# A change to a kernel

A Trainium2 kernel in raw Bass. Each change is traced through the code before it is run; then its result is given, and at the end why.

## The inputs

From the reference program:

~~~python
kernel_name = 'mk_sandwich_d1_jaxref_r8_3e604d'
~~~

The reference program's inputs, by name, type and shape:

~~~text
L0_attn_x: float32 [16, 512, 128]
L0_attn_Wr: float32 [128, 128]
L0_attn_Wk: float32 [128, 128]
L0_attn_Wv: float32 [128, 128]
L0_attn_Wo: float32 [128, 128]
L0_attn_r_mu: float32 [128]
L0_attn_k_mu: float32 [128]
L0_attn_v_mu: float32 [128]
L0_attn_w: float32 [128]
L0_attn_u: float32 [128]
L0_ffn_gate_W: float32 [8, 128]
L0_ffn_w1_e: float32 [8, 128, 512]
L0_ffn_w3_e: float32 [8, 128, 512]
L0_ffn_w2_e: float32 [8, 512, 128]
L0_ffn_w1_s: float32 [8, 128, 64]
L0_ffn_w3_s: float32 [8, 128, 64]
L0_ffn_w2_s: float32 [8, 64, 128]
~~~

## The kernel

This version passes the check below. Parts that the changes do not touch are left out, as marked.

~~~python
from contextlib import ExitStack
import concourse.bass as bass
from concourse import mybir
F32 = mybir.dt.float32
F32R = mybir.dt.float32r
BF16 = mybir.dt.bfloat16
I32 = mybir.dt.int32
ALU = mybir.AluOpType
ACT = mybir.ActivationFunctionType
AX_X = mybir.AxisListType.X
P = 128
EPS = 1e-5
LOWEST = -3.0e38
CONSTS = 21
def wait(eng, sem, value):
    if isinstance(value, int) and value <= 0:
        return
    eng.wait_ge(sem, value)
class Own:
    def __init__(self, eng, sem, per, step, passed=None):
        self.eng, self.sem, self.per, self.base, self.n, self.passed = eng, sem, per, step * per, 0, passed
    def did(self, ins):
        self.n += 1
        ins.then_inc(self.sem, 1)
    def settle(self):
        self.eng.wait_ge(self.sem, self.base + self.n)
        if self.passed is not None:
            self.eng.sem_inc(self.passed, 1)
    def end(self):
        assert self.n == self.per, (self.n, self.per)
def pipeline(eng, count, skew, step, turn=2, new_turn=lambda: None):
    first, last = skew + skew % 2 + 2, count - count % 2
    last -= (last - first) % turn
    for t in range(first):
        step(t, t % turn, t // turn)
    with eng.Fori(0, (last - first) // turn) as i:
        new_turn()
        for n in range(first, first + turn):
            step(turn * i + n, n % turn, i + n // turn)
    new_turn()
    for t in range(last, count + skew):
        step(t, t % turn, t // turn)
def within(t, count):
    return not isinstance(t, int) or 0 <= t < count
def wait_turns(eng, sems, amount, n, at):
    if isinstance(n, int):
        wait(eng, sems[at], amount * (n // len(sems)))
    else:
        eng.wait_ge(sems[at], amount // len(sems) * (n - at))
def build(nc, x_d, Wr_d, Wk_d, Wv_d, Wo_d, rmu_d, kmu_d, vmu_d, w_d, u_d,
          gate_d, w1_d, w3_d, w2_d, w1s_d, w3s_d, w2s_d, out_d):
    NB, T, D = x_d.shape
    E, _, F = w1_d.shape
    NS, _, FS = w1s_d.shape
    J = T // P
    C = F // P
    SEL = 2
    TOK = NB * T
    GROUPS = [(0, 1), (1, 4)] + [(b, b + 4) for b in range(4, NB, 4)]
    SPLITS = 2 * E + 2
    assert D == P and NS * FS == F and NB % 2 == 0 and T == F == 512
    REGION = TOK + P
    SLOTS = SEL * TOK // P + E
    ROWS = E * REGION + E * P
    XW = D + 2
    NOWHERE = float(4 * TOK)
    x_t = x_d.rearrange("b (j p) d -> b p j d", p=P)
    out_t = out_d.rearrange("b (j p) d -> b p j d", p=P)
    xs_d = nc.dram_tensor("xs_rows", [ROWS, XW], F32, kind="Internal").ap()
    ys_d = nc.dram_tensor("ys_rows", [SEL * TOK, D], F32, kind="Internal").ap()
    ys_t = ys_d.rearrange("(b j p k) d -> b p j (k d)", p=P, j=J, k=SEL)
    xfT_d = nc.dram_tensor("xfT_batches", [NB * P, T], F32, kind="Internal").ap()
    with ExitStack() as ctx:
        def sb(name, shape, dt=F32):
            return ctx.enter_context(nc.sbuf_tensor(name, shape, dt))
        def sem(name):
            return ctx.enter_context(nc.semaphore(name))
        def sem2(name):
            return [sem(name + "_even"), sem(name + "_odd")]
        bank = [ctx.enter_context(nc.psum_tensor(f"bank{n}", [P, 512], F32)) for n in range(8)]
        w13h = sb("w13h", [P, E, 2, F], F32R)
# ... lines 82 to 151 left out
        pickedg = sb("pickedg", [P, SEL * J, E])
        gsum = sb("gsum", [P, SEL, J])
        zsum = sb("zsum", [P, J])
        zinv = sb("zinv", [P, J])
        nextrow_i = sb("nextrow_i", [P, E], I32)
        region0 = sb("region0", [P, E])
        tcount = sb("tcount", [P, E])
        tedge = sb("tedge", [P, E, TOK // P])
        tnum = sb("tnum", [P, E])
        tend = sb("tend", [P, E])
        tjump = sb("tjump", [P, E])
        one8 = sb("one8", [P, E])
        slotno = sb("slotno", [P, SLOTS])
        edge0 = sb("edge0", [P, TOK // P])
        past = sb("past", [P, E, SLOTS])
        pastj = sb("pastj", [P, E, SLOTS])
        slot_n = sb("slot_n", [P, SLOTS])
        slot_r = sb("slot_r", [P, SLOTS])
        slot_e = sb("slot_e", [P, SLOTS])
        slot_ne = sb("slot_ne", [P, SLOTS])
        slot_ei = sb("slot_ei", [P, SLOTS], I32)
        slot_row = sb("slot_row", [P, SLOTS], I32)
        xs = sb("xs", [P, 4, XW])
        xsTh = sb("xsTh", [P, 2, P], F32R)
        xsTl = sb("xsTl", [P, 2, P], F32R)
        sg = xT[:, 0, 0:F]
        h = ek
        hT = th
        ys = sb("ys", [P, 2, D])
        yrow = sb("yrow", [P, 4], I32)
        fxT = xfT
        fxTh, fxTl = w13h[:, 0, :, :], w13l[:, 0, :, :]
        fsg = ek
        fh = enk
        y2 = w2[:, 0:4, :, :].rearrange("p (q n) c d -> p q (n c d)", q=2).rearrange("p q (j n) -> p q j n", j=J)
        acc, acc2, fn = xn, ekcnt[:, :, :].rearrange("p q (j d) -> p q j d", d=D), xT[:, 0, 0:J * D].rearrange("p (j d) -> p j d", d=D)
        res = y
        consts, consts0 = sem("consts"), sem("consts0")
        w_small, w_big = sem("w_small"), sem("w_big")
        turned, setup_act, setup_dve = sem("turned"), sem("setup_act"), sem("setup_dve")
        x_in, w13_in = [sem(f"x_in{n}") for n in range(len(GROUPS))], [sem(f"w13_in{n}") for n in range(5)]
        xfT_out, scattered, residual_done = sem2("xfT_out"), sem2("scattered"), sem("residual_done")
        hi_ready, lo_ready = sem("hi_ready"), sem("lo_ready")
        ln1_stats, ln1_rstd = sem("ln1_stats"), sem("ln1_rstd")
        ln3_stats, ln3_rstd = sem("ln3_stats"), sem("ln3_rstd")
        ln2_stats, ln2_rstd = sem("ln2_stats"), sem("ln2_rstd")
        xn_ready, xT_psum, xT_ready = sem("xn_ready"), sem("xT_psum"), sem("xT_ready")
        rk_psum, v_psum, exps_ready = sem("rk_psum"), sem("v_psum"), sem("exps_ready")
        ekcnt_ready, y_ready, attn_psum, an_ready = sem("ekcnt_ready"), sem("y_ready"), sem("attn_psum"), sem("an_ready")
        xf_ready, xfT_psum, xfT_ready = sem("xf_ready"), sem("xfT_psum"), sem("xfT_ready")
        logits_psum, ldiff_ready, expl_ready = sem("logits_psum"), sem("ldiff_ready"), sem("expl_ready")
        both_ready, rank_psum, idx_ready = sem("both_ready"), sem("rank_psum"), sem("idx_ready")
        pads_ready, table_ready = sem("pads_ready"), sem("table_ready")
        padded, padded_unused = sem("padded"), sem("padded_unused")
        xs_in, ys_out = [sem(f"xs_in{n}") for n in range(4)], sem2("ys_out")
        xsT_psum, xsTh_ready, xsT_ready = sem("xsT_psum"), sem("xsTh_ready"), sem("xsT_ready")
        g_psum, u_psum, silu_ready, h_ready = sem("g_psum"), sem("u_psum"), sem("silu_ready"), sem("h_ready")
        hT_psum, hT_ready, y_psum, ys_ready = sem("hT_psum"), sem("hT_ready"), sem("y_psum"), sem("ys_ready")
        yrow_ready = sem("yrow_ready")
        f_in, y2_in, out_done = sem2("f_in"), sem2("y2_in"), sem2("out_done")
        fxTh_ready, fxT_ready = sem("fxTh_ready"), sem("fxT_ready")
        fgu_psum, fsilu, fh_ready = sem("fgu_psum"), sem("fsilu"), sem("fh_ready")
        down_done, shared_used = sem("down_done"), sem("shared_used")
        fstats, frstd, fn_ready, res_ready = sem("fstats"), sem("frstd"), sem("fn_ready"), sem("res_ready")
        own = {k: sem("own_" + k) for k in ("stats1", "ln3", "mix", "ln2", "route", "place", "table", "pool1", "pool3", "pool2",
                                            "acc", "fln", "poolf")}
        act_passed, pool_passed, dve_passed = sem("act_passed"), sem("pool_passed"), sem("dve_passed")
        block = ctx.enter_context(nc.Block())
        ps_xT, ps_xfT, ps_r, ps_k, ps_attn, ps_small = (bank[n] for n in (0, 1, 2, 3, 6, 7))
        ps_v = (bank[4], bank[5])
        ps_logits = ps_small[:, 0:J * E]
        ps_rank = ps_small[:, J * E:2 * J * E]
        ps_total = ps_small[:, 2 * J * E:2 * J * E + E]
        ps_xsT, ps_g, ps_u, ps_hT, ps_y = (bank[n] for n in (0, 1, 2, 3, 4))
        ps_fg, ps_fu, ps_sh = bank[0:2], bank[2:4], bank[4:6]
        def xcols(b):
            v = x_all[:, b, :] if isinstance(b, int) else x_all[:, bass.ds(b, 1), :].rearrange("p a n -> p (a n)")
            return v.rearrange("p (j d) -> p j d", d=D)
        def weight(n):
            half = E // 2
            raw_w = stage[:, n // half % 2, n % half, :]
            if n >= 2 * E:
                return sh_h[:, n - 2 * E, :], sh_l[:, n - 2 * E, :], raw_w
            return w13h[:, n % E, n // E, :], w13l[:, n % E, n // E, :], raw_w
        def first_groups(t):
            return {0: [1], 1: [2, 3], 2: [4]}.get(t, []) if isinstance(t, int) else []
        def splits(t):
            return {1: range(0, E), 2: range(E, 2 * E), 3: range(2 * E, SPLITS)}.get(t, ()) if isinstance(t, int) else ()
        def group_of(b):
            return sum(b >= end for _, end in GROUPS)
        @block.sync
        def _(sp):
            for n, wd in enumerate((Wr_d, Wk_d, Wv_d, Wo_d)):
                sp.dma_start(raw[:, n, :], wd).then_inc(w_small, 16)
            sp.dma_start(xcols(0), x_t[0]).then_inc(x_in[0], 16)
            sp.dma_start(gate_raw[:, :], gate_d).then_inc(w_small, 16)
            for n, vd in enumerate((rmu_d, kmu_d, vmu_d)):
                sp.dma_start(mu[:, n:n + 1], vd.rearrange("(d a) -> d a", a=1)).then_inc(w_small, 16)
            sp.dma_start(wvec[:, :], w_d.rearrange("(d a) -> d a", a=1)).then_inc(w_small, 16)
            sp.dma_start(uvec[:, :], u_d.rearrange("(d a) -> d a", a=1)).then_inc(w_small, 16)
            def load_x(g):
                for b in range(*GROUPS[g]):
                    sp.dma_start(xcols(b), x_t[b]).then_inc(x_in[g], 16)
            def load_w13(n):
                wait(sp, lo_ready, E // 2 * (n - 1))
                if n == 4:
                    for k, wd in enumerate((w1s_d, w3s_d)):
                        sp.dma_start(stage[:, n % 2, k, :].rearrange("p (n f) -> p n f", f=FS), wd.rearrange("n d f -> d n f"))\
                          .then_inc(w13_in[n], 16)
                else:
                    some = slice(n % 2 * (E // 2), (n % 2 + 1) * (E // 2))
                    sp.dma_start(stage[:, n % 2, :, :], (w3_d if n // 2 else w1_d)[some].rearrange("e d f -> d e f"))\
                      .then_inc(w13_in[n], 16)
            for load, n in ((load_x, 1), (load_w13, 0), (load_w13, 1), (load_x, 2), (load_x, 3),
                            (load_w13, 2), (load_x, 4), (load_w13, 3), (load_w13, 4)):
                load(n)
            sp.wait_ge(lo_ready, SPLITS)
            sp.dma_start(w2[:, :, :, :], w2_d.rearrange("e (c f) d -> f e c d", f=P)).then_inc(w_big, 16)
            sp.dma_start(w2s[:, :, :], w2s_d.rearrange("n f d -> (n f) d").rearrange("(c f) d -> f c d", f=P))\
              .then_inc(w_big, 16)
            def mix(t, par, half):
                c = t - 5
                if within(c, NB):
                    sp.wait_ge(xfT_ready, c + 1)
                    sp.dma_start(xfT_d[c * P:(c + 1) * P, :] if isinstance(c, int) else xfT_d[bass.ds(c * P, P), :],
                                 xfT[:, 1 - par, :]).then_inc(xfT_out[1 - par], 16)
            pipeline(sp, NB, 5, mix)
            sp.wait_ge(pads_ready, 1)
            for e in range(E):
                row = sp.value_load(nextrow_i[0:1, e:e + 1], min_val=0, max_val=E * REGION - P)
                sp.dma_start(xs_d[bass.ds(row, P), :], zrow[:, :]).then_inc(padded, 16)
            sp.wait_ge(table_ready, 1)
            for q in range(2):
                sp.wait_ge(scattered[q], NB // 2 * SEL * J * 16)
            sp.wait_ge(padded, E * 16)
            sp.wait_ge(padded_unused, 16)
            def load_slot(k, at, turn):
                if within(k, SLOTS):
                    wait(sp, xsT_psum, k - 3)
                    wait(sp, yrow_ready, k - 3)
                    row = sp.value_load(slot_row[0:1, k:k + 1] if isinstance(k, int) else slot_row[0:1, bass.ds(k, 1)],
                                        min_val=0, max_val=ROWS - P)
                    sp.dma_start(xs[:, at, :], xs_d[bass.ds(row, P), :]).then_inc(xs_in[at], 16)
            pipeline(sp, SLOTS, 4, load_slot, turn=4)
            for q in range(2):
                sp.wait_ge(xfT_out[q], NB // 2 * 16)
            def carry(n, par, half):
                if within(n, NB):
                    wait(sp, fxT_ready, n - 1)
                    sp.dma_start(fxT[:, par, :], xfT_d[n * P:(n + 1) * P, :] if isinstance(n, int)
                                 else xfT_d[bass.ds(n * P, P), :]).then_inc(f_in[par], 16)
                if isinstance(n, int) and n == 1:
                    for q in range(2):
                        sp.wait_ge(ys_out[q], SLOTS // 2 * 16)
                b = n - 1
                if within(b, NB):
                    wait(sp, shared_used, b - 1)
                    src = ys_t[b] if isinstance(b, int) else ys_t[bass.ds(b, 1)].rearrange("a p j d -> p (a j) d")
                    sp.dma_start(y2[:, 1 - par, :, :], src).then_inc(y2_in[1 - par], 16)
                o = n - 4
                if within(o, NB):
                    sp.wait_ge(res_ready, o + 1)
                    dst = out_t[o] if isinstance(o, int) else out_t[bass.ds(o, 1)].rearrange("a p j d -> p (a j) d")
                    sp.dma_start(dst, res[:, par, :].rearrange("p (j d) -> p j d", d=D)).then_inc(out_done[par], 16)
            pipeline(sp, NB, 4, carry)
            for q in range(2):
                sp.wait_ge(out_done[q], NB // 2 * 16)
        @block.gpsimd
        def _(pool):
            g = nc.gpsimd
            g.memset(ident[:, :], 0.0).then_inc(consts0, 1)
            g.memset(upper[:, :], 0.0).then_inc(consts0, 1)
            n = 0
            def const(ins):
                nonlocal n
                n += 1
                ins.then_inc(consts, 1)
            def numbers(out, pattern, base=0, per_partition=0):
                const(g.iota(out, pattern=pattern, base=base, channel_multiplier=per_partition,
                             allow_small_or_imprecise_dtypes=True))
            for tile, value in ((ones[:, :], 1.0), (zrow[:, 0:D], 0.0), (zrow[:, D:D + 1], NOWHERE),
                                (zrow[:, D + 1:XW], 0.0), (mhalf[:, :], -0.5), (one8[:, :], 1.0),
                                (xT[:, 0, 0:2], 0.0), (xT[:, 1, 0:2], 0.0), (Aprev[:, 0:2], 0.0), (Bprev[:, 0:2], 0.0),
                                (cnt[:, 0:1], 0.0)):
                const(g.memset(tile, value))
            numbers(first[:, :, :], [[0, J], [-1, E]], base=E)
            numbers(cnt[:, 1:T], [[1, T - 1]])
            numbers(nextrow[:, :], [[REGION, E]])
            numbers(region0[:, :], [[REGION, E]])
            numbers(slotno[:, :], [[1, SLOTS]])
            numbers(edge0[:, :], [[P, TOK // P]])
            for q in range(2):
                numbers(xf[:, q, :, D], [[2 * P, J]], base=2 * T * (q - 2), per_partition=2)
            pool.wait_ge(consts0, 2)
            const(g.affine_select(out=ident[:, :], in_=ident[:, :], compare_op=ALU.not_equal, fill=1.0, base=0,
                                  pattern=[[-1, P]], channel_multiplier=1))
            const(g.affine_select(out=upper[:, :], in_=upper[:, :], compare_op=ALU.is_ge, fill=1.0, base=0,
                                  pattern=[[-1, P]], channel_multiplier=1))
            assert n == CONSTS
            pool.wait_ge(consts, CONSTS)
            pool.dma_start(xs_d[E * REGION:ROWS, :].rearrange("(a p) d -> p a d", p=P),
                           zrow[:, :].rearrange("p (a d) -> p a d", a=1).to_broadcast([P, E, XW])).then_inc(padded_unused, 16)
            def rsqrt(me, stats_sem, count, ve, nm, rs, nb, done, width):
                pool.wait_ge(stats_sem, count)
                pool.sem_inc(pool_passed, 1)
                me.did(g.tensor_tensor(rs, ve, mhalf[:, 0:width], ALU.pow))
                me.settle()
                g.tensor_tensor(nb, nm, rs, ALU.mult).then_inc(done, 1)
                me.end()
            def rsqrt1(g):
                tiles = slice(GROUPS[g][0] * J, GROUPS[g][1] * J)
                rsqrt(Own(pool, own["pool1"], 1, g, pool_passed), ln1_stats, g + 1,
                      veps1[:, tiles], nmean1[:, tiles], rstd1[:, tiles], nbias1[:, tiles], ln1_rstd,
                      tiles.stop - tiles.start)
            rsqrt1(0)
            def step(t, par, half):
                m, b, r, c, d = t - 2, t - 3, t - 4, t - 5, t - 6
                def scatter(k, q):
                    for j in range(J):
                        pool.indirect_dma_start(
                            xs_d[:, :], bass.IndirectOffsetOnAxis(ap=idx[:, q, k * J + j:k * J + j + 1], axis=0),
                            xf[:, q, j, :], None).then_inc(scattered[q], 16)
                if within(d, NB):
                    scatter(1, par)
                if within(r, NB):
                    rsqrt(Own(pool, own["pool3"], 1, r, pool_passed), ln3_stats, r + 1,
                          veps3[:, par, :], nmean3[:, par, :], rstd3[:, par, :], nbias3[:, par, :], ln3_rstd, J)
                if within(b, NB):
                    rsqrt(Own(pool, own["pool2"], 1, b, pool_passed), ln2_stats, b + 1,
                          veps2[:, :], nmean2[:, :], rstd2[:, :], nbias2[:, :], ln2_rstd, J)
                for group in first_groups(t):
                    rsqrt1(group)
                if within(m, NB):
                    pool.wait_ge(exps_ready, m + 1)
                    pool.sem_inc(pool_passed, 1)
                    wait(pool, y_ready, m - 1)
                    pool.sem_inc(pool_passed, 1)
                    g.tensor_tensor(ekcnt[:, par, :], ek[:, par, :], cnt[:, :], ALU.mult).then_inc(ekcnt_ready, 1)
                if within(c, NB):
                    pool.wait_ge(idx_ready, c + 1)
                    pool.sem_inc(pool_passed, 1)
                    scatter(0, 1 - par)
            pipeline(pool, NB, 6, step)
            def spread(k, at, turn):
                pool.wait_ge(ys_ready, k + 1)
                pool.sem_inc(pool_passed, 1)
                pool.indirect_dma_start(ys_d[:, :], bass.IndirectOffsetOnAxis(ap=yrow[:, at:at + 1], axis=0),
                                        ys[:, at % 2, :], None, bounds_check=SEL * TOK - 1, oob_is_err=False)\
                    .then_inc(ys_out[at % 2], 16)
            pipeline(pool, SLOTS, 0, spread, turn=4)
            def last_norm(b, par, half):
                if within(b, NB):
                    rsqrt(Own(pool, own["poolf"], 1, b, pool_passed), fstats, b + 1,
                          veps2[:, :], nmean2[:, :], rstd2[:, :], nbias2[:, :], frstd, J)
            pipeline(pool, NB, 0, last_norm)
        @block.scalar
        def _(act):
            s = nc.scalar
            act.wait_ge(w_small, 160)
            s.activation(eu[:, :], uvec[:, :], ACT.Exp).then_inc(setup_act, 1)
            act.wait_ge(setup_dve, 2)
            s.activation(decay[:, :], wfull[:, :], ACT.Exp, scale=-1.0).then_inc(setup_act, 1)
            s.activation(grow[:, :], wfull[:, :], ACT.Exp).then_inc(setup_act, 1)
            act.wait_ge(consts, CONSTS)
            def tiles_of(small, b):
                return small[:, b * J:(b + 1) * J] if isinstance(b, int) else small[:, bass.ds(b * J, J)]
            def norm(dst, src, rs, nb):
                for j in range(J):
                    last = s.activation(dst(j), src[:, j, :], ACT.Identity, bias=nb[:, j:j + 1], scale=rs[:, j:j + 1])
                return last
            def step(t, par, half):
                a, m, b, r, c = t - 1, t - 2, t - 3, t - 4, t - 5
                q = 1 - par
                if within(c, NB):
                    wait(act, logits_psum, c - 1)
                    wait_turns(act, xfT_out, 16, c, q)
                    act.wait_ge(xfT_psum, c + 1)
                    s.activation(xfT[:, q, :], ps_xfT[:, :], ACT.Copy).then_inc(xfT_ready, 1)
                if within(m, NB):
                    act.wait_ge(rk_psum, m + 1)
                    wait(act, y_ready, m - 1)
                    wait(act, ekcnt_ready, m - 1)
                    s.activation(th[:, par, :], ps_r[:, :], ACT.Tanh, scale=0.5)
                    s.activation(enk[:, par, :], ps_k[:, :], ACT.Exp, scale=-1.0)
                    s.activation(ek[:, par, :], ps_k[:, :], ACT.Exp).then_inc(exps_ready, 1)
                if within(c, NB):
                    act.wait_ge(ldiff_ready, c + 1)
                    s.activation(expl[:, q, :], ldiff[:, :, :].rearrange("p j e -> p (j e)"), ACT.Exp)\
                     .then_inc(expl_ready, 1)
                if within(a, NB):
                    act.wait_ge(ln1_rstd, group_of(a) + 1 if isinstance(a, int) else len(GROUPS))
                    wait(act, xT_psum, a)
                    act.sem_inc(act_passed, 1)
                    norm(lambda j: xn[:, j, :], xcols(a), tiles_of(rstd1, a), tiles_of(nbias1, a)).then_inc(xn_ready, 1)
                    wait(act, v_psum, a - 1)
                    act.wait_ge(xT_psum, a + 1)
                    s.activation(xT[:, q, 2:T + 2], ps_xT[:, :], ACT.Copy).then_inc(xT_ready, 1)
                for n in splits(t):
                    if n % (E // 2) == 0:
                        act.wait_ge(w13_in[n // (E // 2)], 32 if n == 2 * E else 16)
                        act.sem_inc(act_passed, 1)
                    hi, _, raw_w = weight(n)
                    s.activation(hi, raw_w, ACT.Copy).then_inc(hi_ready, 1)
                if within(r, NB):
                    wait_turns(act, scattered, SEL * J * 16, r, par)
                    act.wait_ge(ln3_rstd, r + 1)
                    act.sem_inc(act_passed, 1)
                    norm(lambda j: xf[:, par, j, 0:D], xcols(r), rstd3[:, par, :], nbias3[:, par, :])\
                        .then_inc(xf_ready, 1)
                if within(b, NB):
                    wait(act, residual_done, b)
                    act.wait_ge(ln2_rstd, b + 1)
                    norm(lambda j: an[:, j, :], ps_attn[:, :].rearrange("p (j d) -> p j d", d=D), rstd2, nbias2)\
                        .then_inc(an_ready, 1)
            pipeline(act, NB, 5, step)
            act.wait_ge(y_ready, NB)
            act.wait_ge(v_psum, NB)
            def tile(k, par, half):
                if within(k - 4, SLOTS):
                    act.wait_ge(yrow_ready, k - 3)
                    wait_turns(act, ys_out, 16, k - 4, par)
                    act.wait_ge(y_psum, k - 3)
                    s.activation(ys[:, par, :], ps_y[:, 0:D], ACT.Copy).then_inc(ys_ready, 1)
                if within(k - 3, SLOTS):
# ... lines 476 to 488 left out
            act.wait_ge(hT_psum, SLOTS)
            def shared(t, par, half):
                m, r = t - 1, t - 3
                def silu(c):
                    if within(m, NB):
                        act.wait_ge(fgu_psum, C * m + (c + 1))
                        wait(act, fh_ready, C * m + (c - 1))
                        s.activation(fsg[:, c % 2, :], ps_fg[c % 2][:, :], ACT.Silu).then_inc(fsilu, 1)
                def part(js):
                    if within(r, NB):
                        for j in js:
                            last = s.activation(fn[:, j, :], acc2[:, 1 - par, j, :], ACT.Identity,
                                                bias=nbias2[:, j:j + 1], scale=rstd2[:, j:j + 1])
                        return last
                silu(0)
                if within(r, NB):
# ... lines 505 to 512 left out
                if within(t, NB):
                    act.wait_ge(f_in[par], 16 * half + 16)
                    wait(act, fgu_psum, C * (t - 1))
                    s.activation(fxTh[:, par, :], fxT[:, par, :], ACT.Copy).then_inc(fxTh_ready, 1)
# ... lines 517 to 519 left out
        def _(pe):
# ... lines 521 to 526 left out
            pe.wait_ge(setup_dve, 11)
            def step(t, par, half):
                a, m, b, c = t - 1, t - 2, t - 3, t - 5
                def project(n, dst):
                    p.matmul(dst[:, :], mix_w[:, n, 0, :], xT[:, par, 2:T + 2], start=True, stop=False)
                    return p.matmul(dst[:, :], mix_w[:, n, 1, :], xT[:, par, 1:T + 1], start=False, stop=True)
                if within(m, NB):
                    pe.wait_ge(xT_ready, m + 1)
# ... lines 535 to 575 left out
            def split(dst, left, right, last_stop=True):
                (lh, ll), (rh, rl) = left, right
                p.matmul(dst, ll, rh, start=True, stop=False)
                p.matmul(dst, lh, rl, start=False, stop=False)
                return p.matmul(dst, lh, rh, start=False, stop=True)
            pe.wait_ge(w_big, 32)
            pe.wait_ge(lo_ready, 2 * E)
            pe.wait_ge(table_ready, 1)
            def expert(k):
                return pe.value_load(slot_ei[0:1, k:k + 1] if isinstance(k, int) else slot_ei[0:1, bass.ds(k, 1)],
                                     min_val=0, max_val=E - 1)
            known = []
            def tile(k, at, turn):
                q = 1 - at % 2
                def up(dst, n):
                    wh, wl = (w[:, bass.ds(known[-1], 1), n, :].rearrange("p a f -> p (a f)") for w in (w13h, w13l))
                    return split(dst[:, :], (xsTh[:, q, :], xsTl[:, q, :]), (wh, wl))
                known.append(expert(k - 1) if within(k - 1, SLOTS) else None)
                if within(k - 3, SLOTS):
                    wait(pe, h_ready, k - 2)
# ... lines 596 to 598 left out
                if within(k - 1, SLOTS):
                    if isinstance(k, int) and k == 1:
                        pe.wait_ge(xsT_ready, 1)
                    else:
                        pe.wait_ge(h_ready, k - 1)
                    up(ps_g, 0).then_inc(g_psum, 1)
# ... lines 605 to 609 left out
                if within(k - 3, SLOTS):
                    e3 = known[-3] if len(known) >= 3 else expert(k - 3)
                    pe.wait_ge(hT_ready, k - 2)
                    for c in range(C):
# ... lines 614 to 619 left out
            pe.wait_ge(ys_ready, SLOTS)
            def shared(m, par, half):
                def up(c):
                    wait(pe, fh_ready, C * m + (c - 1))
                    x = (fxTh[:, par, :], fxTl[:, par, :])
                    for n, dst in enumerate((ps_fg, ps_fu)):
                        last = split(dst[c % 2][:, :], (sh_h[:, n, c * P:(c + 1) * P], sh_l[:, n, c * P:(c + 1) * P]), x)
                    last.then_inc(fgu_psum, 1)
                def down(b, q, c):
                    pe.wait_ge(fh_ready, C * b + (c + 1))
                    if c == 0:
                        wait(pe, shared_used, b - 1)
                    for j in range(J):
                        last = p.matmul(ps_sh[q][:, j * P:(j + 1) * P], fh[:, c % 2, j * P:(j + 1) * P], w2s[:, c, :],
                                        start=(c == 0 and j == 0), stop=(c == C - 1), skip_group_check=True)
                    last.then_inc(down_done, 1)
# ... lines 636 to 646 left out
        def _(dve):
            v = nc.vector
            stats1 = Own(dve, own["stats1"], NB * J + len(GROUPS), 0)
            def first_stats(g):
                start, stop = GROUPS[g]
                dve.wait_ge(x_in[g], 16 * (stop - start))
                dve.sem_inc(dve_passed, 1)
                for b in range(start, stop):
                    for j in range(J):
                        stats1.did(v.bn_stats(st1[:, (b - start) * J + j, :], xcols(b)[:, j, :]))
                stats1.settle()
                dve.sem_inc(dve_passed, 1)
                for n in range((stop - start) * J):
                    last = v.bn_aggr(mv1[:, start * J + n, :], st1[:, n, :])
                stats1.did(last)
                stats1.settle()
                tiles = slice(start * J, stop * J)
                v.tensor_scalar(veps1[:, tiles], mv1[:, tiles, 1], EPS, None, ALU.add)
                v.tensor_scalar(nmean1[:, tiles], mv1[:, tiles, 0], -1.0, None, ALU.mult).then_inc(ln1_stats, 1)
# ... lines 666 to 681 left out
            def over(small):
                return small.rearrange("p (j a) -> p j a", a=1).to_broadcast([P, J, E])
            def step(t, par, half):
                m, b, r, c = t - 2, t - 3, t - 4, t - 5
# ... lines 686 to 697 left out
                best = xf[:, cp, :, D + 1]
                def low(n):
                    hi, lo, raw_w = weight(n)
                    dve.wait_ge(hi_ready, n + 1)
                    v.tensor_tensor(lo, raw_w, hi.bitcast(F32), ALU.subtract).then_inc(lo_ready, 1)
                def m_ekv():
                    dve.wait_ge(v_psum, m + 1)
                    mix_next.did(v.tensor_tensor(ekv[:, :], ps_v[par][:, :], ek[:, par, :], ALU.mult))
                def m_bprev():
                    dve.wait_ge(exps_ready, m + 1)
                    mix_next.did(v.tensor_tensor_scan(Bprev[:, 2:T], grow[:, 1:T - 1], enk[:, par, 1:T - 1], 0.0,
                                                      ALU.mult, ALU.add))
                def m_vb():
                    mix.settle()
                    mix.did(v.tensor_tensor(vb[:, :], ekv[:, :], Bprev[:, :], ALU.mult))
                def m_aprev():
                    mix.did(v.tensor_tensor_scan(Aprev[:, 2:T], decay[:, 1:T - 1], ekv[:, 1:T - 1], 0.0,
                                                 ALU.mult, ALU.add))
                def m_cnt():
                    mix.settle()
                    dve.wait_ge(ekcnt_ready, b + 1)
                    mix.did(v.tensor_tensor(vb[:, :], vb[:, :], ekcnt[:, bp, :], ALU.add))
                def m_wkv():
                    mix.settle()
                    mix.did(v.scalar_tensor_tensor(out=vb[:, :], in0=vb[:, :], scalar=eu[:, 0:1], in1=Aprev[:, :],
                                                   op0=ALU.mult, op1=ALU.add))
                def m_y():
                    mix.settle()
                    mix.end()
                    wait(dve, attn_psum, b - 1)
                    v.scalar_tensor_tensor(out=y[:, bp, :], in0=th[:, bp, :], scalar=1.0, in1=vb[:, :],
                                           op0=ALU.add, op1=ALU.mult).then_inc(y_ready, 1)
                def l_stats(j):
                    if j == 0:
                        dve.wait_ge(attn_psum, b + 1)
                        dve.sem_inc(dve_passed, 1)
                    ln2.did(v.bn_stats(st2[:, j, :], ps_attn[:, j * P:(j + 1) * P]))
                def l_aggr():
                    ln2.settle()
                    dve.sem_inc(dve_passed, 1)
                    for j in range(J):
                        last = v.bn_aggr(mv2[:, j, :], st2[:, j, :])
                    ln2.did(last)
                def l_done():
                    ln2.settle()
                    ln2.end()
                    wait(dve, an_ready, b)
                    v.tensor_scalar(veps2[:, :], mv2[:, :, 1], EPS, None, ALU.add)
                    v.tensor_scalar(nmean2[:, :], mv2[:, :, 0], -1.0, None, ALU.mult).then_inc(ln2_stats, 1)
                def r_max():
                    dve.wait_ge(logits_psum, c + 1)
                    route.did(v.tensor_reduce(lmax[:, :], logits, AX_X, ALU.max))
                def r_diff():
                    route.settle()
                    wait(dve, expl_ready, c)
                    v.tensor_tensor(ldiff[:, :, :], logits, over(lmax[:, :]), ALU.subtract).then_inc(ldiff_ready, 1)
                def r_cand():
                    dve.wait_ge(ldiff_ready, c + 1)
                    route.did(v.scalar_tensor_tensor(out=cand[:, :, :], in0=ldiff[:, :, :], scalar=0.0,
                                                     in1=first[:, :, :], op0=ALU.is_equal, op1=ALU.mult))
                def r_best():
                    route.settle()
                    wait_turns(dve, scattered, SEL * J * 16, c, cp)
                    route.did(v.tensor_reduce(best, cand[:, :, :], AX_X, ALU.max))
                def r_one():
                    route.settle()
                    route.did(v.tensor_tensor(one, cand[:, :, :], over(best), ALU.is_equal))
                def r_rest():
                    route.settle()
                    route.did(v.scalar_tensor_tensor(out=rest[:, :, :], in0=one, scalar=LOWEST, in1=ldiff[:, :, :],
                                                     op0=ALU.mult, op1=ALU.add))
                def r_rmax():
                    route.settle()
                    route.did(v.tensor_reduce(rmax[:, :], rest[:, :, :], AX_X, ALU.max))
                def r_cand2():
                    route.settle()
                    route.did(v.tensor_tensor(cand2[:, :, :], rest[:, :, :], over(rmax[:, :]), ALU.is_equal))
                def r_cand3():
                    route.settle()
                    route.did(v.tensor_tensor(cand3[:, :, :], cand2[:, :, :], first[:, :, :], ALU.mult))
                def r_best2():
                    route.settle()
                    route.did(v.tensor_reduce(cbest2[:, :], cand3[:, :, :], AX_X, ALU.max))
                def r_two():
                    route.settle()
                    route.did(v.tensor_tensor(two, cand3[:, :, :], over(cbest2[:, :]), ALU.is_equal))
                def r_both():
                    route.settle()
                    route.end()
                    v.tensor_tensor(both[:, :], chosen[:, 0, :], chosen[:, 1, :], ALU.add).then_inc(both_ready, 1)
                def twice(x):
                    return x.rearrange("p (a n) -> p a n", a=1).to_broadcast([P, SEL, J * E])
                def p_gates():
                    dve.wait_ge(expl_ready, c + 1)
                    place.did(v.tensor_tensor(pickedg[:, :, :].rearrange("p (k j) e -> p k (j e)", k=SEL), chosen[:, :, :],
                                              twice(expl[:, cp, :]), ALU.mult))
                    place.did(v.tensor_reduce(zsum[:, :], expl[:, cp, :].rearrange("p (j e) -> p j e", e=E), AX_X, ALU.add))
                    place.did(v.tensor_scalar(xf[:, cp, :, D], xf[:, cp, :, D], float(2 * 2 * T), None, ALU.add))
                def p_sums():
                    place.settle()
                    place.did(v.tensor_reduce(gsum[:, :, :].rearrange("p k j -> p (k j)"), pickedg[:, :, :], AX_X, ALU.add))
                    place.did(v.reciprocal(zinv[:, :], zsum[:, :]))
                def p_rank():
                    dve.wait_ge(rank_psum, c + 1)
                    place.did(v.tensor_tensor(rank[:, :, :], ps_rank.rearrange("p (j e) -> p j e", e=E),
                                              nextrow[:, :].rearrange("p (a e) -> p a e", a=1).to_broadcast([P, J, E]),
                                              ALU.add))
                def p_gates2():
                    place.settle()
                    place.did(v.tensor_tensor(nextrow[:, :], ps_total, nextrow[:, :], ALU.add))
                    eight = slice(c * 8, c * 8 + 8) if isinstance(c, int) else bass.ds(c * 8, 8)
                    place.did(v.scalar_tensor_tensor(
                        out=gates_all[:, eight].rearrange("p (k j) -> p k j", k=SEL), in0=gsum[:, :, :], scalar=0.5,
                        in1=zinv[:, :].rearrange("p (a j) -> p a j", a=1).to_broadcast([P, SEL, J]),
                        op0=ALU.mult, op1=ALU.mult))
                def p_pick():
                    place.did(v.tensor_tensor(picked[:, :, :].rearrange("p (k j) e -> p k (j e)", k=SEL), chosen[:, :, :],
                                              twice(rank[:, :, :].rearrange("p j e -> p (j e)")), ALU.mult))
                def p_rows():
                    place.settle()
                    place.did(v.tensor_reduce(posf[:, :], picked[:, :, :], AX_X, ALU.add))
                    place.settle()
                    place.end()
                    v.tensor_copy(idx[:, cp, :], posf[:, :]).then_inc(idx_ready, 1)
                def residual():
                    dve.wait_ge(an_ready, r + 1)
                    rsd.did(v.tensor_tensor(xcols(r), an[:, :, :], xcols(r), ALU.add))
                    rsd.settle()
                    rsd.end()
                def third_stats():
                    dve.sem_inc(dve_passed, 1)
                    for j in range(J):
                        ln3.did(v.bn_stats(st3[:, j, :], xcols(r)[:, j, :]))
                def third_aggr():
                    ln3.settle()
                    dve.sem_inc(dve_passed, 1)
                    wait(dve, xf_ready, r - 1)
                    dve.sem_inc(dve_passed, 1)
                    for j in range(J):
                        last = v.bn_aggr(mv3[:, rp, j, :], st3[:, j, :])
                    ln3.did(last)
                    ln3.settle()
                    ln3.end()
                    v.tensor_scalar(veps3[:, rp, :], mv3[:, rp, :, 1], EPS, None, ALU.add)
                    v.tensor_scalar(nmean3[:, rp, :], mv3[:, rp, :, 0], -1.0, None, ALU.mult).then_inc(ln3_stats, 1)
                def run(has, *parts):
                    if has:
                        for part in parts:
                            part() if callable(part) else part[0](*part[1:])
                run(has_b, m_vb, m_aprev, m_cnt, m_wkv, m_y)
                run(has_r, residual, third_stats, third_aggr)
                for n in splits(t):
                    low(n)
                for j in range(J):
                    run(has_b, (l_stats, j))
                run(has_c, r_max)
                run(has_b, l_aggr)
                run(has_c, r_diff)
                run(has_b, l_done)
                run(has_c, r_cand)
                run(has_m, m_bprev)
                run(has_c, r_best, r_one, r_rest)
                run(has_m, m_ekv)
                run(has_c, r_rmax, r_cand2, r_cand3, r_best2, r_two, r_both, p_gates, p_sums, p_rank, p_gates2, p_pick,
                    p_rows)
                for g in first_groups(t):
                    first_stats(g)
            pipeline(dve, NB, 5, step)
            dc = Own(dve, own["table"], 12, 0)
            def do(ins):
                dc.did(ins)
                dc.settle()
            dve.wait_ge(own["place"], NB * 10)
            v.tensor_copy(nextrow_i[:, :], nextrow[:, :]).then_inc(pads_ready, 1)
            dve.wait_ge(w_big, 32)
            dc.did(v.tensor_scalar(w2s[:, :, :], w2s[:, :, :], 0.5 / NS, None, ALU.mult))
            do(v.tensor_tensor(tcount[:, :], nextrow[:, :], region0[:, :], ALU.subtract))
            do(v.tensor_tensor(tedge[:, :, :],
                               tcount[:, :].rearrange("p (e a) -> p e a", a=1).to_broadcast([P, E, TOK // P]),
                               edge0[:, :].rearrange("p (a n) -> p a n", a=1).to_broadcast([P, E, TOK // P]), ALU.is_gt))
            do(v.tensor_reduce(tnum[:, :], tedge[:, :, :], AX_X, ALU.add))
            dc.did(v.tensor_tensor_scan(tend[:, :], one8[:, :], tnum[:, :], 0.0, ALU.mult, ALU.add))
            do(v.tensor_scalar(tjump[:, :], tnum[:, :], -float(P), float(REGION), ALU.mult, ALU.add))
            slots = slotno[:, :].rearrange("p (a n) -> p a n", a=1).to_broadcast([P, E, SLOTS])
            do(v.tensor_tensor(past[:, :, :], slots,
                               tend[:, :].rearrange("p (e a) -> p e a", a=1).to_broadcast([P, E, SLOTS]), ALU.is_ge))
            dc.did(v.tensor_reduce(slot_n[:, :], past[:, :, :].rearrange("p e n -> p n e"), AX_X, ALU.add))
            do(v.tensor_tensor(pastj[:, :, :], past[:, :, :],
                               tjump[:, :].rearrange("p (e a) -> p e a", a=1).to_broadcast([P, E, SLOTS]), ALU.mult))
            dc.did(v.tensor_reduce(slot_r[:, :], pastj[:, :, :].rearrange("p e n -> p n e"), AX_X, ALU.add))
            do(v.tensor_scalar(slot_e[:, :], slot_n[:, :], float(E - 1), None, ALU.min))
            do(v.tensor_scalar(slot_ne[:, :], slot_e[:, :], -1.0, float(E), ALU.mult, ALU.add))
            dc.end()
            v.tensor_copy(slot_ei[:, :], slot_e[:, :])
            v.scalar_tensor_tensor(out=slot_row[:, :], in0=slotno[:, :], scalar=float(P), in1=slot_r[:, :],
                                   op0=ALU.mult, op1=ALU.add).then_inc(table_ready, 1)
            def tile(k, at, turn):
                par = at % 2
                if within(k, SLOTS):
                    dve.wait_ge(xsTh_ready, k + 1)
                    v.tensor_tensor(xsTl[:, par, :], ps_xsT[:, 0:P], xsTh[:, par, :].bitcast(F32), ALU.subtract)\
                     .then_inc(xsT_ready, 1)
                if within(k - 1, SLOTS):
                    wait(dve, hT_psum, k - 2)
                    dve.wait_ge(silu_ready, k)
                    dve.wait_ge(u_psum, k)
                    v.tensor_tensor(h[:, 1 - par, :], ps_u[:, :], sg, ALU.mult).then_inc(h_ready, 1)
                if within(k, SLOTS):
                    dve.wait_ge(xs_in[at], 16 * turn + 16)
                    if not isinstance(k, int) or k >= 4:
                        wait_turns(dve, ys_out, 16, k - 2, par)
                    ne = slot_ne[:, k:k + 1] if isinstance(k, int) else slot_ne[:, bass.ds(k, 1)]
                    v.scalar_tensor_tensor(out=yrow[:, at:at + 1], in0=xs[:, at, D + 1:D + 2], scalar=ne,
                                           in1=xs[:, at, D:D + 1], op0=ALU.not_equal, op1=ALU.add).then_inc(yrow_ready, 1)
            pipeline(dve, SLOTS, 4, tile, turn=4)
            dve.wait_ge(ys_ready, SLOTS)
            def combine(t, par, half):
                m, b, r = t - 1, t - 2, t - 3
                acc_own = Own(dve, own["acc"], 3 * J + 1, b)
                has_b = within(b, NB)
                if has_b:
                    gate = [gates_all[:, b * 8 + n:b * 8 + n + 1] if isinstance(b, int)
                            else gates_all[:, bass.ds(b * 8 + n, 1)] for n in range(SEL * J)]
                def hidden(c):
                    if within(m, NB):
                        dve.wait_ge(fsilu, C * m + (c + 1))
                        wait(dve, down_done, C * m + (c - 1))
                        v.tensor_tensor(fh[:, c % 2, :], ps_fu[c % 2][:, :], fsg[:, c % 2, :], ALU.mult)\
                         .then_inc(fh_ready, 1)
                hidden(0)
                if has_b:
                    dve.wait_ge(down_done, C * (b + 1))
                    dve.wait_ge(y2_in[par], 8 * (b - par) + 16 if not isinstance(b, int) else 16 * (b // 2) + 16)
                    for j in range(J):
                        acc_own.did(v.scalar_tensor_tensor(out=acc[:, j, :], in0=y2[:, par, j, 0:D], scalar=gate[j],
                                                           in1=ps_sh[par][:, j * P:(j + 1) * P], op0=ALU.mult, op1=ALU.add))
                hidden(1)
                if has_b:
                    acc_own.settle()
                    wait(dve, fn_ready, b - 1)
                    for j in range(J):
                        acc_own.did(v.scalar_tensor_tensor(out=acc2[:, par, j, :], in0=y2[:, par, j, D:2 * D],
                                                           scalar=gate[J + j], in1=acc[:, j, :], op0=ALU.mult, op1=ALU.add))
                hidden(2)
                if has_b:
                    acc_own.settle()
                    dve.sem_inc(dve_passed, 1)
                    for j in range(J):
                        acc_own.did(v.bn_stats(st2[:, j, :], acc2[:, par, j, :]))
                if within(t, NB):
                    dve.wait_ge(fxTh_ready, t + 1)
# ... lines 949 to 968 left out
_INS = ['L0_attn_x', 'L0_attn_Wr', 'L0_attn_Wk', 'L0_attn_Wv', 'L0_attn_Wo', 'L0_attn_r_mu', 'L0_attn_k_mu',
        'L0_attn_v_mu', 'L0_attn_w', 'L0_attn_u', 'L0_ffn_gate_W', 'L0_ffn_w1_e', 'L0_ffn_w3_e', 'L0_ffn_w2_e',
        'L0_ffn_w1_s', 'L0_ffn_w3_s', 'L0_ffn_w2_s']
_OUTS = [((16, 512, 128), 'float32')]
def kernel(**inputs):
# ... lines 974 to 979 left out
    for name in _INS:
        a = _np.ascontiguousarray(inputs[name])
        arrays[f"in_{name}_dram"] = a
        args.append(nc.dram_tensor(f"in_{name}_dram", a.shape, _mybir.dt.from_np(a.dtype), kind="ExternalInput").ap())
    for i, (shape, dtype) in enumerate(_OUTS):
        dt = _mybir.dt.from_np(_np.dtype(dtype))
        args.append(nc.dram_tensor(f"out_{i}_dram", shape, dt, kind="ExternalOutput").ap())
    build(nc, *args)
    r = _run(nc, [arrays], core_ids=[0])
    return r.results[0]["out_0_dram"]
~~~

## The check

Each version is built for the chip and then run in the instruction-level simulator with its race detector on. The run must end, and the outputs must be finite and agree with the reference within bounds. A version can fail by a data race, a semaphore race, a deadlock, NaN or inf, wrong values, a read of memory that it has not written, or a refusal by the build. The simulator fills memory that was never written with NaN and refuses most reads of bytes that still belong to an earlier tile.

## Change 1, to the kernel above

~~~diff
--- before.py
+++ after.py
@@ -234,9 +234,12 @@
                 return sh_h[:, n - 2 * E, :], sh_l[:, n - 2 * E, :], raw_w
             return w13h[:, n % E, n // E, :], w13l[:, n % E, n // E, :], raw_w
         def first_groups(t):
-            return {0: [1], 1: [2, 3], 2: [4]}.get(t, []) if isinstance(t, int) else []
+            return {0: [1], 1: [2], 2: [3], 5: [4]}.get(t, []) if isinstance(t, int) else []
         def splits(t):
-            return {1: range(0, E), 2: range(E, 2 * E), 3: range(2 * E, SPLITS)}.get(t, ()) if isinstance(t, int) else ()
+            if not isinstance(t, int):
+                return ()
+            half = E // 2
+            return {1: range(0, E), 2: range(E, E + half), 3: range(E + half, 2 * E), 5: range(2 * E, SPLITS)}.get(t, ())
         def group_of(b):
             return sum(b >= end for _, end in GROUPS)
         @block.sync
@@ -379,14 +382,14 @@
                 if within(b, NB):
                     rsqrt(Own(pool, own["pool2"], 1, b, pool_passed), ln2_stats, b + 1,
                           veps2[:, :], nmean2[:, :], rstd2[:, :], nbias2[:, :], ln2_rstd, J)
-                for group in first_groups(t):
-                    rsqrt1(group)
                 if within(m, NB):
                     pool.wait_ge(exps_ready, m + 1)
                     pool.sem_inc(pool_passed, 1)
                     wait(pool, y_ready, m - 1)
                     pool.sem_inc(pool_passed, 1)
                     g.tensor_tensor(ekcnt[:, par, :], ek[:, par, :], cnt[:, :], ALU.mult).then_inc(ekcnt_ready, 1)
+                for group in first_groups(t):
+                    rsqrt1(group)
                 if within(c, NB):
                     pool.wait_ge(idx_ready, c + 1)
                     pool.sem_inc(pool_passed, 1)
~~~

### Trace

1. The hunks.
 - `first_groups`: group 3 stays at t=2 alone, group 2 alone at t=1, group 4 moves from t=2 to t=5. It touches `st1`, `veps1`, `nmean1`, `rstd1`, `nbias1`, `x_in`, `ln1_stats`, `ln1_rstd`, `own["stats1"]`, `own["pool1"]`.
 - `splits`: t=2 takes E..E+half-1, t=3 takes E+half..2E-1, and the shared pair 2E, 2E+1 goes to t=5. It touches `stage`, `w13h`, `w13l`, `sh_h`, `sh_l`, `w13_in`, `hi_ready`, `lo_ready`.
 - gpsimd: the `rsqrt1` loop moves below the `ekcnt` product.

2. Are t=3 and t=5 still Python integers on every engine? `first = skew + skew % 2 + 2` is 8 for skew 5 and 8 for skew 6. The traced loop covers 8..15, so 0..7 are integers on sync, scalar, vector and gpsimd. No group or split is dropped.

3. Do the statistics arrive for the scalar engine in time? `act.wait_ge(ln1_rstd, group_of(a) + 1 ...)` with a=t-1 needs 1 at t=1, 2 at t=2..4, 3 at t=5..7, and `len(GROUPS)`=5 from the loop at t=8. Vector supplies group 1 at the end of t=0, group 2 at t=1, group 3 at t=2, group 4 at t=5. The counts stay in order 1..5, so `ln1_stats, g + 1` keeps its meaning. `st1` is reused only after `stats1.settle()`. In itself this schedule is sufficient.

4. Does the moved `rsqrt1` block gpsimd? At t=2, m=0, it first waits `exps_ready` for 1. Scalar raises that in its t=2 step before its norm for a=1, and that norm asks only for group 1, done by gpsimd at t=0. At t=5 the product waits `exps_ready` 4 and `y_ready` 2; batch 1's y is made by vector at t=4. The loop itself adds no cycle here.

5. Split numbering, with E=8, half=4 (taken from the fixed eight-wide gate layout and the name `one8`; the argument is the same for another even E). The boundaries 0, 4, 8, 12, 16 all fall at the start of a wait `n % (E // 2) == 0`. Sync loads chunk 2 at `lo_ready` 4, chunk 3 at 8, chunk 4 at 12. The values reach 8 after t=1, 12 after t=2 and 16 after t=3. Each stage half is overwritten only once its lows are made, so no race appears. `weight(16)` and `weight(17)` read stage half 0, filled by chunk 4 with `w13_in[4]` at 32.

6. Where inside step 5 do the two engines put split 16? Until now splits ran at t=1..3, when c=t-5 was negative. At t=5, c=0, and the c parts of the step are live.
 Scalar, in order: the `xfT` copy; the exps for m=3; then `act.wait_ge(ldiff_ready, c + 1)`, that is 1; then the norm for a=4; only then `s.activation(hi, raw_w, ACT.Copy).then_inc(hi_ready, 1)` for n=16.
 Vector, in order: the b=2 parts; residual and third statistics for r=1; then `for n in splits(t): low(n)`, where `dve.wait_ge(hi_ready, n + 1)` asks for 17; only later `run(has_c, r_diff)`, which carries the sole printed increment of `ldiff_ready`.

7. Can either wait be met from elsewhere? `hi_ready` stands at 16 after t=3, one per split, and the 17th comes only from scalar's n=16 copy. `ldiff_ready` stands at 0, as no earlier step has c within range. Scalar's queue is in order, so the copy behind the `ldiff_ready` wait is not reached; vector's `r_diff` sits behind the `hi_ready` wait in the same way. Scalar waits for vector's `r_diff`, and vector waits for scalar's copy: a closed cycle. The Trainium skill's page on debugging hangs names an unsatisfiable set of semaphore waits as a cause of this kind.

8. The other engines behind it. Sync stays at `sp.wait_ge(lo_ready, SPLITS)` with `lo_ready` at 16, never 18. Gpsimd in step 5 reaches `rsqrt1(4)`, which waits `ln1_stats` 5, given at the end of vector's step 5, so it stops as well. None of them raises `hi_ready` or `ldiff_ready`.

9. Omitted lines: those at the head of vector's step presumably define `has_c` as a range test. If it were false at c=0, `ldiff_ready` would not reach 1 either, so scalar would still hang. The PE lines left out cannot break the cycle by the printed increments.

10. Weighing. The cycle between `ldiff_ready` and `hi_ready` in step 5 does not depend on timing and is met before any output. No race or uninitialised read was found earlier in the moved loads. The forecast is a deadlock in the sixth step of the mixing pipeline.

Verdict before the run: it deadlocks (chance of passing: 3 in 100).

### Result

The version deadlocked.

~~~text
DeadlockException: Deadlock detected!
simulate(): machine quiescent with 8 timeline(s) still parked — deadlock:
  Core 0: DVE waits for ACT, ACT waits for DVE.
  The program has branches, so an instruction said to be still to come may never run.
  Core 0: DVE is stuck at I-4064 (TensorTensor, kernel.py:705): hi_ready (Sem122) is 16 and must be >= 17. ACT I-1302 (Activation, kernel.py:457) would add 1, but comes 9 instructions after I-1289, where ACT is stuck; 1 more instruction would add to it.
  Core 0: ACT is stuck at I-1289 (Activation, kernel.py:442): ldiff_ready (Sem144) is 0 and must be >= 1. DVE I-4082 (TensorTensor, kernel.py:756) would add 1, but comes 13 instructions after I-4064, where DVE is stuck; 9 more instructions would add to it.
  Core 0: PL is stuck at I-671 (EventSemaphore, just before kernel.py:360): ln2_stats (Sem128) is 2 and must be >= 3. DVE I-4086 (TensorScalarPtr, kernel.py:749) would add 1, but comes 16 instructions after I-4064, where DVE is stuck; 7 more instructions would add to it.
  Core 0: PE is stuck at I-2173 (EventSemaphore, just before kernel.py:568): xn_ready (Sem130) is 4 and must be >= 5. ACT I-1296 (Activation, kernel.py:423) would add 1, but comes 5 instructions after I-1289, where ACT is stuck; 5 more instructions would add to it.
  Core 0: SP is stuck at I-88 (DMACopy, kernel.py:272): lo_ready (Sem123) is 16 and must be >= 18. DVE I-4064 (TensorTensor, kernel.py:705) would add 1, but DVE is stuck at it; 1 more instruction would add to it.
~~~

## Trying a fix

Steps 6 and 7 found it: vector at `hi_ready` 16 of 17 and scalar at `ldiff_ready` 0 of 1 are that cycle. A repair must run splits 16 and 17 while `c` is negative; t=4 does, without reordering either engine's step.

~~~diff
--- before.py
+++ after.py
@@ -240,5 +240,5 @@
                 return ()
             half = E // 2
-            return {1: range(0, E), 2: range(E, E + half), 3: range(E + half, 2 * E), 5: range(2 * E, SPLITS)}.get(t, ())
+            return {1: range(0, E), 2: range(E, E + half), 3: range(E + half, 2 * E), 4: range(2 * E, SPLITS)}.get(t, ())
         def group_of(b):
             return sum(b >= end for _, end in GROUPS)
~~~

At t=4 `c` is -1, so scalar reaches split 16 without `ldiff_ready`. Its earlier waits need `y_ready` 1, from vector's step 3, and PE results that can rest on `y_ready` 2, raised before `low`. Chunk 4 starts at `lo_ready` 12, reached in step 3, and sync gets 18 after step 4. Group 4 stays at t=5, before the loop asks for 5. The risk left is a second fault in steps not yet run, or in PE lines not shown; success looks likely. Chance of passing: 88 in 100.

The patched version passed the check.

The run confirms that the shared pair at t=4 ends the deadlock and passes; it was not run on a chip. The patch cures the fault, giving up only t=5 for the pair. "A repair must run splits 16 and 17 while `c` is negative" is false: `low` after `r_diff` would also open the cycle. "`lo_ready` 12, reached in step 3" is false: step 2 reaches it. The forecast's PE clause guesses at left-out lines.

## Why change 1 failed

Two in-order engines close a cycle when the increment that each one needs from the other is queued behind the other's own blocked wait. The order of the instructions comes from the code, and the skill's tensor engine page gives ScalarE and VectorE strict FIFO queues.

In the first kernel the shared pair ran at t=3, where c=-2 and scalar had no `ldiff_ready` wait. A chip would hang too (not run).

The trace in hindsight. The forecast was right. Steps 6 and 7 decided it, and the patched version bears them out.

Step 1, "group 3 stays at t=2 alone", is false: the old table had `1: [2, 3]`, so group 3 moved from t=1 to t=2.

Step 8, "Gpsimd in step 5 reaches `rsqrt1(4)`", is false: it stops earlier, at the `ln2_stats` wait for b=2, 2 against 3.

Step 5 rests on a guess for E. The "eight-wide gate layout" is SEL*J, not E. The message's 18 for `SPLITS` confirms E=8. Step 9 presumed the left-out definition of `has_c`. The result settles that the instruction of `r_diff` does exist behind the blocked one, and that PE and sync do not break the cycle.

To carry over. When work shared by two in-order engines moves to another pipeline step, list which conditional parts are live there and compare, on both engines, the position of the moved wait and increment against every other wait and increment that the two exchange in that step, directly or through a third engine.
